# Late phase: LoRA and router product moved to plain fp32 on copied y columns, with the tail's PE order rearranged

A Trainium2 kernel in raw Bass, reviewed for correctness before it was run.

## The reference

~~~python
import numpy as np
import jax
import jax.numpy as jnp
def _softmax(x, axis=-1):
    return jax.nn.softmax(x, axis=axis)
def _gelu(x):
    return jax.nn.gelu(x, approximate=True)
def _silu(x):
    return jax.nn.silu(x)
def _sigmoid(x):
    return jax.nn.sigmoid(x)
def _layernorm(x, axis=-1, eps=1e-05):
    m = jnp.mean(x, axis=axis, keepdims=True)
    v = jnp.var(x, axis=axis, keepdims=True)
    return (x - m) / jnp.sqrt(v + eps)
def _scatter_add(tgt, idx, src, axis=0):
    return tgt.at[idx].add(src)
def _segment_sum(src, seg, n):
    return jax.ops.segment_sum(src, seg, n)
kernel_name = 'mk_flamingo_gated_d1_seqx_r8_d55453'
def setup_inputs(seed: int=0):
    np.random.seed(seed)
    _w = jnp.asarray
    def _rec_inputs():
        import jax
        import jax.numpy as jnp
        _rk = jax.random.key(seed)
        x = 7.22e-05 + 1 * jax.random.normal(jax.random.fold_in(_rk, 1), (8, 128, 512), jnp.float32)
        _lenS = 128 - jax.random.randint(jax.random.fold_in(_rk, 7), (8,), 0, max(1, 128 // 4) + 1, jnp.int32)
        _lenS2 = 128 - jax.random.randint(jax.random.fold_in(_rk, 8), (8,), 0, max(1, 128 // 4) + 1, jnp.int32)
        _ctx_4096P = jax.random.normal(jax.random.fold_in(_rk, 11), (8, 16, 512), jnp.float32)
        _ctx_4096c = jax.random.dirichlet(jax.random.fold_in(_rk, 511), 0.3 * jnp.ones((16,), jnp.float32), (8, 128))
        _ctx_4096t = jnp.einsum('bsk,bkd->bsd', _ctx_4096c, _ctx_4096P)
        _ctx_4096t = _ctx_4096t * jax.lax.rsqrt(jnp.mean(jnp.square(_ctx_4096t)) + 1e-12) * 0.953939
        ctx_4096 = 4.13588e-05 + 0.999923 * (_ctx_4096t + 0.3 * jax.random.normal(jax.random.fold_in(_rk, 611), (8, 128, 512), jnp.float32))
        _validS = jnp.arange(128)[None, :] < _lenS[:, None]
        _validS2 = jnp.arange(128)[None, :] < _lenS2[:, None]
        _causal = jnp.tril(jnp.ones((128, 128), dtype=bool))
        mask_BxSxS2_bk0 = jnp.logical_not(jnp.broadcast_to(_validS2[:, None, :], (8, 128, 128)))
        _g = jax.random.normal(jax.random.fold_in(_rk, 9001), (2, 1), jnp.float32)
        _g = jnp.sign(_g) * jnp.maximum(jnp.abs(_g), 1.0) + (_g == 0) * 1.0
        g_xattn = _g[0]
        g_ffn = _g[1]
        return (x, ctx_4096, mask_BxSxS2_bk0, g_xattn, g_ffn)
    x, ctx_4096, mask_BxSxS2_bk0, g_xattn, g_ffn = _rec_inputs()
    def _L0_xattn_setup():
        import jax, jax.numpy as jnp
        import numpy as np
        B, LQ, LK, D, H, DH = (2, 128, 128, 512, 32, 128)
        EPS = 1e-05
        def _rmsnorm(x, weight):
            var = jnp.mean(jnp.square(x), axis=-1, keepdims=True)
            return x * jax.lax.rsqrt(var + EPS) * weight
        key = jax.random.key(seed)
        ks = jax.random.split(key, 8)
        scale = 0.02
        return {'hidden_states': jax.random.normal(ks[0], (B, LQ, D), jnp.float32), 'key_value_states': jax.random.normal(ks[1], (B, LK, D), jnp.float32), 'attention_mask': jax.random.randint(ks[2], (B, LQ, LK), 0, 2) > 0, 'position_bias': jax.random.normal(ks[3], (H, LQ, LK), jnp.float32), 'ln_weight': jnp.ones((D,), jnp.float32), 'w_q': jax.random.normal(ks[4], (H * DH, D), jnp.float32) * scale, 'w_k': jax.random.normal(ks[5], (H * DH, D), jnp.float32) * scale, 'w_v': jax.random.normal(ks[6], (H * DH, D), jnp.float32) * scale, 'w_out': jax.random.normal(ks[7], (D, H * DH), jnp.float32) * scale}
    _L0_xattn_all = _L0_xattn_setup()
    _L0_xattn_in = {k: v for k, v in _L0_xattn_all.items() if k in ('position_bias', 'ln_weight', 'w_q', 'w_k', 'w_v', 'w_out')}
    del _L0_xattn_all
    def _L0_ffn_setup():
        import jax, jax.numpy as jnp
        import numpy as np
        SCALING = 32.0 / 16.0
        key = jax.random.key(seed)
        ks = jax.random.split(key, 7)
        B, T, D, O, R, E = (4, 256, 512, 512, 16, 8)
        x = jax.random.normal(ks[0], (B, T, D), dtype=jnp.float32)
        base_W = jax.random.normal(ks[1], (O, D), dtype=jnp.float32) * D ** (-0.5)
        base_b = jax.random.normal(ks[2], (O,), dtype=jnp.float32) * 0.01
        router_W = jax.random.normal(ks[3], (2 * E - 1, D), dtype=jnp.float32) * D ** (-0.5)
        router_b = jax.random.normal(ks[4], (2 * E - 1,), dtype=jnp.float32) * 0.01
        A = jax.random.normal(ks[5], (E, R, D), dtype=jnp.float32) * D ** (-0.5)
        Bm = jax.random.normal(ks[6], (E, O, R), dtype=jnp.float32) * R ** (-0.5)
        assigned_idx = 0
        others = [i for i in range(E) if i != assigned_idx]
        expert_map = jnp.array([assigned_idx] * E + others, dtype=jnp.int32)
        return {'x': x, 'base_W': base_W, 'base_b': base_b, 'router_W': router_W, 'router_b': router_b, 'A': A, 'B': Bm, 'expert_map': expert_map}
    _L0_ffn_all = _L0_ffn_setup()
    _L0_ffn_in = {k: v for k, v in _L0_ffn_all.items() if k in ('base_W', 'base_b', 'router_W', 'router_b', 'A', 'B', 'expert_map')}
    del _L0_ffn_all
    return {'x': x, 'ctx_4096': ctx_4096, 'mask_BxSxS2_bk0': mask_BxSxS2_bk0, 'g_xattn': g_xattn, 'g_ffn': g_ffn, 'L0_xattn_position_bias': _L0_xattn_in['position_bias'], 'L0_xattn_ln_weight': _L0_xattn_in['ln_weight'], 'L0_xattn_w_q': _L0_xattn_in['w_q'], 'L0_xattn_w_k': _L0_xattn_in['w_k'], 'L0_xattn_w_v': _L0_xattn_in['w_v'], 'L0_xattn_w_out': _L0_xattn_in['w_out'], 'L0_ffn_base_W': _L0_ffn_in['base_W'], 'L0_ffn_base_b': _L0_ffn_in['base_b'], 'L0_ffn_router_W': _L0_ffn_in['router_W'], 'L0_ffn_router_b': _L0_ffn_in['router_b'], 'L0_ffn_A': _L0_ffn_in['A'], 'L0_ffn_B': _L0_ffn_in['B'], 'L0_ffn_expert_map': _L0_ffn_in['expert_map']}
def reference(x, ctx_4096, mask_BxSxS2_bk0, g_xattn, g_ffn, L0_xattn_position_bias, L0_xattn_ln_weight, L0_xattn_w_q, L0_xattn_w_k, L0_xattn_w_v, L0_xattn_w_out, L0_ffn_base_W, L0_ffn_base_b, L0_ffn_router_W, L0_ffn_router_b, L0_ffn_A, L0_ffn_B, L0_ffn_expert_map):
    import jax
    import jax.numpy as jnp
    def _L0_xattn_ref(hidden_states, key_value_states, attention_mask, position_bias, ln_weight, w_q, w_k, w_v, w_out):
        import jax, jax.numpy as jnp
        import numpy as np
        B, LQ, LK, D, H, DH = (2, 128, 128, 512, 32, 128)
        EPS = 1e-05
        def _rmsnorm(x, weight):
            var = jnp.mean(jnp.square(x), axis=-1, keepdims=True)
            return x * jax.lax.rsqrt(var + EPS) * weight
        x = _rmsnorm(hidden_states, ln_weight)
        b, lq, _ = x.shape
        lk = key_value_states.shape[1]
        h_q = (x @ w_q.T).reshape(b, lq, H, DH)
        h_k = (key_value_states @ w_k.T).reshape(b, lk, H, DH)
        h_v = (key_value_states @ w_v.T).reshape(b, lk, H, DH)
        score = jnp.einsum('bqhd,bkhd->bhqk', h_q, h_k)
        score = score + position_bias[None]
        m = attention_mask[:, None]
        score = jnp.where(m, score, -jnp.inf)
        score = jax.nn.softmax(score, axis=-1)
        score = jnp.where(m, score, 0.0)
        attn = jnp.einsum('bhqk,bkhd->bqhd', score, h_v).reshape(b, lq, H * DH)
        out = attn @ w_out.T
        return hidden_states + out
    def _L0_ffn_ref(x, base_W, base_b, router_W, router_b, A, B, expert_map):
        import jax, jax.numpy as jnp
        import numpy as np
        SCALING = 32.0 / 16.0
        E = A.shape[0]
        base_out = jnp.einsum('btd,od->bto', x, base_W) + base_b
        logits = jnp.einsum('btd,nd->btn', x, router_W) + router_b
        probs = jax.nn.softmax(logits, axis=-1)
        topk_p, topk_i = jax.lax.top_k(probs, E)
        mapped = expert_map[topk_i]
        onehot = (mapped[..., None] == jnp.arange(E)).astype(x.dtype)
        w = jnp.einsum('btk,btke->bte', topk_p, onehot)
        h = jnp.einsum('btd,erd->bter', x, A)
        lora = jnp.einsum('bter,eor->bto', h * w[..., None], B) * SCALING
        return base_out + lora
    x = x + jnp.tanh(g_xattn[0]) * _L0_xattn_ref(_layernorm(x, axis=-1), ctx_4096, mask_BxSxS2_bk0, L0_xattn_position_bias, L0_xattn_ln_weight, L0_xattn_w_q, L0_xattn_w_k, L0_xattn_w_v, L0_xattn_w_out)
    x = x + jnp.tanh(g_ffn[0]) * _L0_ffn_ref(_layernorm(x, axis=-1), L0_ffn_base_W, L0_ffn_base_b, L0_ffn_router_W, L0_ffn_router_b, L0_ffn_A, L0_ffn_B, L0_ffn_expert_map)
    return x
_drawn_inputs = setup_inputs
def setup_inputs(seed=0):
    import zlib
    import numpy as np
    out = dict(_drawn_inputs(seed))
    spreads = {'L0_xattn_ln_weight': (1.0, 0.2)}
    factors = {'L0_ffn_base_b': 8.0, 'L0_ffn_router_b': 8.0}
    for name, (base, spread) in spreads.items():
        noise = np.random.default_rng([zlib.crc32(name.encode()), seed]).standard_normal(out[name].shape)
        drawn = base * np.exp(spread * noise) if base else spread * noise
        out[name] = jnp.asarray(drawn.astype(out[name].dtype))
    for name, factor in factors.items():
        out[name] = (out[name] * factor).astype(out[name].dtype)
    return out
~~~

## The kernel before

This version passed the check below.

Parts that the change does not touch are left out, as marked.

~~~python
from contextlib import ExitStack
import concourse.bass as bass
from concourse import mybir
F32 = mybir.dt.float32
F32R = mybir.dt.float32r
U8 = mybir.dt.uint8
I32 = mybir.dt.int32
ALU = mybir.AluOpType
ACT = mybir.ActivationFunctionType
AX = mybir.AxisListType
P = 128
B, S, D = 8, 128, 512
H, DH = 32, 128
DC = D // P
HALVES = 2
BH = B // HALVES
TH = BH * S
G = H // 2
JOBS = 2 * G
HU = 4
GROUPS = H // HU
UNITS = B * GROUPS
LAST = UNITS - B
PLAIN = 2
EARLY = 2
Q32 = S // 32
NR, E, R = 15, 8, 16
ER = E * R
RW = ER + 16
LN_EPS = 1e-5
RMS_EPS = 1e-5
LORA_SCALE = 2.0
MASKED = 2.0 ** 100
B11, B21, B12, B22 = 0, 1, 2, 3
X_KEPT = {B11: 0, B21: 1, B22: 2}
T1, T2, T3, T4 = 0, 1, 2, 3
A11, A12, S1, S2, S3, S4, A22, A21 = range(8)
def build(nc, x, ctxT, mask, g_xattn, g_ffn, bias, lnw, wqk, wv, wo, baseT, base_b, loraR, router_b,
          lora_B, expert_map, qk_units, p_rows, out):
    with ExitStack() as ctx:
        def psum(name, shape):
            return ctx.enter_context(nc.psum_tensor(name, shape, F32))
        def sem(name):
            return ctx.enter_context(nc.semaphore(name))
        def sb(name, shape, dt=F32):
            return ctx.enter_context(nc.sbuf_tensor(name, shape, dt))
        def loaded_and_low(name, shape):
            with ExitStack() as until_split:
                raw = until_split.enter_context(nc.sbuf_tensor(f"{name}_raw", shape, F32))
            return raw, sb(f"{name}_lo", shape, F32R)
        c_hi, c_lo = sb("c_hi", [P, 4, 2, TH], F32R), sb("c_lo", [P, 4, 2, TH], F32R)
        acc = sb("acc", [P, B, D])
        maskneg = sb("maskneg", [P, B, S])
# ... lines 54 to 80 left out
        with ExitStack() as first_phase:
            def sb_a(name, shape, dt=F32):
                return first_phase.enter_context(nc.sbuf_tensor(name, shape, dt))
            t_hi, t_lo = sb_a("t_hi", [P, 4, 2, TH], F32R), sb_a("t_lo", [P, 4, 2, TH], F32R)
            x_hi, x_lo = sb_a("x_hi", [P, 3, 2, TH], F32R), sb_a("x_lo", [P, 3, 2, TH], F32R)
            stage = sb_a("stage", [P, 4, 2, TH])
            xn = sb_a("xn", [P, 4, D])
            ct_more = sb_a("ct_more", [P, 2, 2, TH])
            w_raw = sb_a("w_raw", [P, 2, 8, 2 * DH])
            spare_a = sb_a("spare_a", [P, 3, TH])
            w_hi, w_lo = sb_a("w_hi", [P, 2, 7, 2 * DH], F32R), sb_a("w_lo", [P, 2, 7, 2 * DH], F32R)
            U1 = sb_a("U1", [P, TH])
            U2 = sb_a("U2", [P, 2, TH])
            U3 = sb_a("U3", [P, TH])
            unit_out = sb_a("unit_out", [P, 4, TH])
        V = sb("V", [P, 8, HU, DH])
        v_hi1, (v_raw1, v_lo1) = sb("v_hi1", [P, DC, HU * DH], F32R), loaded_and_low("v1", [P, DC, HU * DH])
        o_hi1, (o_raw1, o_lo1) = sb("o_hi1", [P, HU, D], F32R), loaded_and_low("o1", [P, HU, D])
        hwT_hi, hwT_lo = (sb(n, [P, BH * S], F32R)[:, :] for n in ("hwT_hi", "hwT_lo"))
        unused = sb("unused", [P, 2, D])
        v_hi0, (v_raw0, v_lo0) = sb("v_hi0", [P, DC, HU * DH], F32R), loaded_and_low("v0", [P, DC, HU * DH])
        o_hi0, (o_raw0, o_lo0) = sb("o_hi0", [P, HU, D], F32R), loaded_and_low("o0", [P, HU, D])
        qk = sb("qk", [P, 4, HU, 2, S])
        bias4 = sb("bias4", [P, 2, HU, S])
        bm = sb("bm", [P, HU, S])
        s_sb, p_exp, p_norm = sb("s_sb", [P, HU, S]), sb("p_exp", [P, HU, S]), sb("p_norm", [P, HU, S])
        out_more = sb("out_more", [P, D])
        y_ring = sb("y_ring", [P, 2, D])
        spare = sb("spare", [P, D])
        p_blocks, pT = sb("p_blocks", [P, 2, Q32, HU, 32]), sb("pT", [P, 4, Q32, HU, 32])
        x_again = sb("x_again", [P, 2, D])
        A_hi, A_lo = sb("A_hi", [P, 2, HU, S], F32R), sb("A_lo", [P, 2, HU, S], F32R)
        v_raw, v_hi, v_lo = [v_raw0, v_raw1], [v_hi0, v_hi1], [v_lo0, v_lo1]
        o_raw, o_hi, o_lo = [o_raw0, o_raw1], [o_hi0, o_hi1], [o_lo0, o_lo1]
        picked = spare[:, 0:BH * E * NR].rearrange("p (i e n) -> p i e n", i=BH, e=E)
        base_raw, w_base_hi, w_base_lo = o_raw0, o_hi0, o_lo0
        loraR_raw, loraR_hi, loraR_lo = (v[:, 0:2, :].rearrange("p c n -> p (c n)")[:, 0:DC * RW].rearrange(
            "p (c n) -> p c n", c=DC) for v in (v_raw0, v_hi0, v_lo0))
        loraB_raw, w_loraB_hi, w_loraB_lo = v_raw0[:, 2, :], v_hi0[:, 2, :], v_lo0[:, 2, :]
        Sb = psum("Sb", [P, BH, 2, S])
        Ab = psum("Ab", [P, BH, 2, S])
        Kb = psum("Kb", [P, D])
        Vb = psum("Vb", [P, D])
        QP = psum("QP", [P, TH])
        Ob = psum("Ob", [P, D])
        ld_w0 = [sem("ld_w0a"), sem("ld_w0b")]
        ld_w = [sem("ld_w0"), sem("ld_w1")]
        ld_c = [[sem(f"ld_c{k}_{c}") for c in range(2)] for k in range(4)]
        ld_x = [sem("ld_xA"), sem("ld_xB")]
        ld_lnw, ld_mask, ld_gate, ld_small = sem("ld_lnw"), sem("ld_mask"), sem("ld_gate"), sem("ld_small")
        ld_bias = sem("ld_bias")
        ld_bb = sem("ld_bb")
        ld_wv, ld_o = ([ld_c[k][c] for k in range(4)] for c in range(2))
        ld_qk = [sem(f"ld_qk{k}") for k in range(4)]
        ld_base, ld_lora, ld_loraB = sem("ld_base"), sem("ld_lora"), sem("ld_loraB")
        ld_x2 = [sem("ld_x2A"), sem("ld_x2B")]
        st = [sem(f"st{i}") for i in range(4)]
# ... lines 138 to 154 left out
        hidden_done, xn_done, xt_psum, xev_done = (sem(n) for n in ("hidden_done", "xn_done", "xt_psum", "xev_done"))
        x_hi_done, x_lo_done = sem("x_hi_done"), sem("x_lo_done")
        tanh_done, mask_done, valid_done = sem("tanh_done"), sem("mask_done"), sem("valid_done")
        wv_hi_done, wv_lo_done = sem("wv_hi_done"), sem("wv_lo_done")
        wo_hi_done, wo_lo_done = sem("wo_hi_done"), sem("wo_lo_done")
        scores_done, pv_done = sem("scores_done"), sem("pv_done")
        blocks_done, rows_done = sem("blocks_done"), sem("rows_done")
        pt_done = [sem("pt_done0"), sem("pt_done1")]
        a_hi_done, a_lo_done = sem("a_hi_done"), sem("a_lo_done")
        s_done, exp_done, bm_done = sem("s_done"), sem("exp_done"), sem("bm_done")
        max_done, rinv_done, rscale_done, norm_done = (sem(n) for n in (
            "max_done", "rinv_done", "rscale_done", "norm_done"))
        v_done, v_out = sem("v_done"), sem("v_out")
        o_done, acc_done = sem("o_done"), sem("acc_done")
        f_w_hi, f_w_lo = sem("f_w_hi"), sem("f_w_lo")
        f_u, f_x1, f_bn, f_mv = sem("f_u"), sem("f_x1"), sem("f_bn"), sem("f_mv")
        f_stat, f_rstd, f_y = sem("f_stat"), sem("f_rstd"), sem("f_y")
        f_yt, f_yhi, f_ylo = sem("f_yt"), sem("f_yhi"), sem("f_ylo")
        f_rl, f_lg, f_chain, f_exp = sem("f_rl"), sem("f_lg"), sem("f_chain"), sem("f_exp")
        f_hw, f_hwt, f_hwhi, f_hwlo = sem("f_hw"), sem("f_hwt"), sem("f_hwhi"), sem("f_hwlo")
        f_base, f_x1b, f_out, f_tb = sem("f_base"), sem("f_x1b"), sem("f_out"), sem("f_tb")
        block = ctx.enter_context(nc.Block())
        def reached(eng, s, n):
            if not isinstance(n, int) or n > 0:
                eng.wait_ge(s, n)
        def f32(ap):
            return ap.bitcast(F32)
        def tok(j):
            return slice(j * S, (j + 1) * S)
        def flat(t):
            names = "abcd"[:len(t.shape) - 1]
            return t.ap().rearrange(f"p {' '.join(names)} -> p ({' '.join(names)})")
        X = [flat(Sb)[:, 0:D], flat(Sb)[:, D:2 * D]]
        Y = flat(Ab)[:, 0:D]
        Z = [flat(Ab)[:, D:2 * D], Kb[:, :]]
# ... lines 190 to 202 left out
        def x_columns_psum(j):
            chunks = xT_bank.rearrange("p (c n) -> p c n", c=DC)
            return chunks if j < BH else chunks[:, 2:4, :]
        def c_tile(t, j, c):
            return t[:, 2 * (j // BH) + c // 2, c % 2, tok(j % BH)]
        def c_columns(t, j):
# ... lines 209 to 222 left out
        out_bank = [Ob[:, :], QP[:, :], Ob[:, :], Vb[:, :], Ob[:, :], Vb[:, :], Ob[:, :], Vb[:, :]]
        yT_bank = [QP[:, :], Kb[:, :]] * 3 + [QP[:, :], QP[:, :]]
        RL = [flat(Sb)[:, k * D:k * D + 2 * RW].rearrange("p (i n) -> p i n", i=2) for k in range(2)]
        base_bank = [flat(Ab)[:, 0:D], flat(Ab)[:, D:2 * D], Ob[:, :], Vb[:, :]]
# ... lines 227 to 231 left out
        def _(sp):
# ... lines 233 to 288 left out
            for n in range(JOBS + 1):
# ... lines 290 to 294 left out
                if n == 19:
                    for k in range(4):
                        sp.wait_ge(t_lo_done[k], 2)
                    for k in range(DC):
                        load_wv(0, 0, k)
                    for k in range(HU):
# ... lines 301 to 339 left out
            def group(g, q):
                first, last = (isinstance(g, int) and g == n for n in (0, GROUPS - 1))
                for b in range(4 if first else 0, B):
# ... lines 343 to 348 left out
                        sp.wait_ge(scores_done, B * g + b + 1)
                        load_unit(g + (b + 4) // B, (b + 4) % B)
                    load_blocks(*before)
                    if 1 <= b <= 4 and not last:
                        load_wv(g + 1, 1 - q, b - 1)
                    if b >= 5 and not last:
                        load_wo(g + 1, 1 - q, b - 5)
                    if b == 0:
                        load_wo(g, q, 3)
                    if b == (4 if first else 1) and not last:
                        load_bias(g + 1, 1 - q)
                    if first and b > 3 and b < 7:
                        store((R22, R21, R12)[b - 4], JOBS - 1)
                    if last and b == 0:
                        for j in range(2):
                            sp.dma_start(x_again[:, j, :], x[:, j, :]).then_inc(ld_x2[j], 16)
                        sp.wait_ge(v_done, LAST)
                        sp.dma_start(loraR_raw, loraR).then_inc(ld_lora, 16)
                        sp.dma_start(loraB_raw, lora_B).then_inc(ld_loraB, 16)
                    if last and b >= 2:
                        sp.wait_ge(f_u, b - 1)
                        sp.dma_start(x_again[:, b % 2, :], x[:, b, :]).then_inc(ld_x2[b % 2], 16)
                    if last and b == 5:
                        sp.wait_ge(o_done, LAST)
                        sp.dma_start(base_raw[:, :, :], baseT).then_inc(ld_base, 16)
            first_units()
            group(0, 0)
            with sp.Fori(0, GROUPS // 2 - 1) as pair:
                for k in range(2):
                    group(2 * pair + 1 + k, 1 - k)
            group(GROUPS - 1, 1)
            store_blocks(GROUPS - 1, B - 1)
            load_blocks(GROUPS - 1, B - 1)
            for j in range(B):
                sp.wait_ge(f_out, j + 1)
# ... lines 384 to 387 left out
        def _(pool):
            pool.memset(ident[:, :], 0.0).then_inc(ident_zero, 1)
            pool.memset(half_neg[:, :], -0.5).then_inc(consts_done, 1)
            pool.iota(eidx[:, :], pattern=[[1, E]], base=0, channel_multiplier=0).then_inc(consts_done, 1)
            pool.wait_ge(ident_zero, 1)
            pool.affine_select(out=ident[:, :], in_=ident[:, :], compare_op=ALU.not_equal, fill=1.0,
                               base=0, pattern=[[-1, P]], channel_multiplier=1).then_inc(ident_done, 1)
            pool.wait_ge(consts_done, 2)
            def first_weights_lo(n):
# ... lines 397 to 419 left out
            def split_wv_lo(g, q, k):
                pool.wait_ge(wv_hi_done, DC * g + k + 1)
                pool.tensor_tensor(v_lo[q][:, k, :], v_raw[q][:, k, :], f32(v_hi[q][:, k, :]),
                                   ALU.subtract).then_inc(wv_lo_done, 1)
# ... lines 424 to 427 left out
            def bias_and_mask(g, b, q):
# ... lines 429 to 433 left out
                pool.tensor_tensor(bm[:, :, :], bias4[:, q, :, :], maskneg[:, b:b + 1, :].broadcast_to([P, HU, S]),
                                   ALU.add).then_inc(bm_done, 1)
            def late_low(n, lo, raw, hi):
                pool.wait_ge(f_w_hi, n + 1)
                pool.tensor_tensor(lo, raw, f32(hi), ALU.subtract).then_inc(f_w_lo, 1)
            def late_root(j):
                h, i = j // BH, j % BH
# ... lines 441 to 443 left out
            def step(g, b, q):
                t = B * g + b
                first, last = (isinstance(g, int) and g == n for n in (0, GROUPS - 1))
                if last and b == 6:
                    late_root(0)
                if b < B - 1:
                    bias_and_mask(g, b + 1, q)
                elif not last:
                    bias_and_mask(g + 1, 0, 1 - q)
                if b < 3 and not first:
                    split_wo_lo(g, q, b + 1)
                if first and 4 <= b <= 6:
                    for k in ((0,), (1, 2), (3,))[b - 4]:
                        split_wv_lo(1, 1, k)
                elif not first and not last and 3 <= b <= 6:
                    split_wv_lo(g + 1, 1 - q, b - 3)
                if not last and b == 7:
                    split_wo_lo(g + 1, 1 - q, 0)
                if last and b == 3:
                    late_low(0, loraR_lo, loraR_raw, loraR_hi)
                if last and b == 4:
                    late_low(1, w_loraB_lo, loraB_raw, w_loraB_hi)
            for n in range(PLAIN - 1, JOBS):
                if n == G:
                    x_sum_lo(T3)
                if PLAIN <= n < JOBS - 1:
                    first_weights_lo(n + 1)
                if n in (4, 8):
                    rms_root(n // 8)
                if n in (3, 7):
                    layernorm_root(n // 7)
                if n + 1 < JOBS:
                    last_weights_lo(n + 1)
                if n == G - 1:
                    x_sum_lo(T2)
                if 22 <= n < 22 + DC:
                    split_wv_lo(0, 0, n - 22)
                if 26 <= n < 26 + HU:
                    split_wo_lo(0, 0, n - 26)
            bias_and_mask(0, 0, 0)
            bias_and_mask(0, 1, 0)
            bias_and_mask(0, 2, 0)
            bias_and_mask(0, 3, 0)
            bias_and_mask(0, 4, 0)
            for b in range(4, B):
                step(0, b, 0)
            with pool.Fori(0, GROUPS // 2 - 1) as pair:
                for k in range(2):
                    for b in range(B):
                        step(2 * pair + 1 + k, b, 1 - k)
            for b in range(B):
                step(GROUPS - 1, b, 1)
            def base_low(k):
                late_low(2 + k, w_base_lo[:, k, :], base_raw[:, k, :], w_base_hi[:, k, :])
            late_root(1)
            base_low(0)
            late_root(2)
            base_low(1)
            late_root(3)
            base_low(2)
            late_root(4)
            base_low(3)
            for j in range(5, B):
                late_root(j)
            pool.wait_ge(f_tb, 1)
            for j in range(B):
                pool.wait_ge(f_x1, j + 1)
                reached(pool, f_out, j - 1)
                if j < 2:
                    pool.wait_ge(exp_done, UNITS)
                    pool.wait_ge(s_done, UNITS)
                pool.tensor_tensor(x1b[j % 2], acc[:, j, :], row_bc[:, :], ALU.add).then_inc(f_x1b, 1)
        @block.scalar
        def _(act):
            def high(dst, src, done):
                act.activation(dst, src, ACT.Copy).then_inc(done, 1)
            def context_hi(k, c):
                act.wait_ge(ld_c[k][c], 16)
                high(c_hi[:, k, c, :], stage[:, k, c, :], c_hi_done[k])
            def plain_first_hi(n):
                if n == 0:
# ... lines 525 to 569 left out
            def unit(i, n, src):
                reached(act, st[i], 16 * n)
                act.activation(unit_out[:, i, :], src, ACT.Copy).then_inc(unit_done[i], 1)
            def plain_unit_out(i, n):
                act.wait_ge(plain_done, 4 * n + i + 1)
# ... lines 575 to 598 left out
            def x_evict(j):
                act.wait_ge(xt_psum, j + 1)
                if j == 0:
                    for k in range(4):
                        act.wait_ge(c_lo_done[k], 2)
                    act.wait_ge(t_lo_done[T4], 1)
                act.activation(c_columns(stage, j), xT_bank.rearrange("p (c n) -> p c n", c=DC),
                               ACT.Copy).then_inc(xev_done, 1)
                high(x_columns(x_hi, j), x_columns_psum(j), x_hi_done)
            def x_sum_hi(k, m):
# ... lines 609 to 619 left out
                reached(act, o_done, u - 1)
                high(A_hi[:, r, :, :], a_bank(r), a_hi_done)
            def exponentials(u):
                act.wait_ge(max_done, u + 1)
                reached(act, norm_done, u)
                for i in range(HU):
                    last = act.activation(p_exp[:, i, :], s_sb[:, i, :], ACT.Exp, bias=negmax[:, i:i + 1],
                                          accum_out=rowsum[:, i:i + 1])
                last.then_inc(exp_done, 1)
            def v_evict(u, b):
                act.wait_ge(v_done, u + 1)
                reached(act, pv_done, u - 7)
                act.activation(V[:, b % 8, :, :], heads(v_bank(u, b)), ACT.Copy).then_inc(v_out, 1)
            def late_high(hi, raw):
                high(hi, raw, f_w_hi)
            def y_hi(j):
                act.wait_ge(f_yt, j + 1)
                high(c_columns(c_hi, j), yT_bank[j].rearrange("p (c n) -> p c n", c=DC), f_yhi)
            def step(g, b, q):
                t = B * g + b
                first, last = (isinstance(g, int) and g == n for n in (0, GROUPS - 1))
                if not (first and b < 4):
                    attention_hi(t - 4, b % 2)
                v_evict(t, b)
                if first and b == 6:
                    split_wv_hi(1, 1, 3)
                exponentials(t)
                if b < 3 and not first:
                    split_wo_hi(g, q, b + 1)
                if first and 4 <= b <= 5:
                    for k in ((0,), (1, 2))[b - 4]:
                        split_wv_hi(1, 1, k)
                elif not first and not last and 3 <= b <= 6:
                    split_wv_hi(g + 1, 1 - q, b - 3)
                if not last and b == 7:
                    split_wo_hi(g + 1, 1 - q, 0)
                if last and b == 3:
                    act.wait_ge(ld_lora, 16)
                    late_high(loraR_hi, loraR_raw)
                if last and b == 4:
                    act.wait_ge(ld_loraB, 16)
                    late_high(w_loraB_hi, loraB_raw)
                if last and b == 7:
                    act.wait_ge(ld_base, 16)
                    late_high(w_base_hi[:, 0, :], base_raw[:, 0, :])
            plain_first_hi(0)
            context_hi(B11, 0)
            context_hi(B11, 1)
            context_hi(B21, 0)
            context_hi(B21, 1)
            plain_last_hi(0)
            for k in (B12, B22):
                context_hi(k, 0)
                context_hi(k, 1)
            plain_first_hi(1)
            plain_last_hi(1)
# ... lines 676 to 688 left out
            for n in range(PLAIN, JOBS + 1):
# ... lines 690 to 732 left out
                if n == 3:
                    act.wait_ge(ld_gate, 32)
                    act.activation(tgate[:, :], gate[:, :], ACT.Tanh).then_inc(tanh_done, 1)
                if 22 <= n < 22 + DC:
                    split_wv_hi(0, 0, n - 22)
                if 26 <= n < 26 + HU:
# ... lines 739 to 762 left out
            for k in (1, 2, 3):
                late_high(w_base_hi[:, k, :], base_raw[:, k, :])
            attention_hi(UNITS - 3, 1)
            y_hi(0)
# ... lines 767 to 780 left out
        def _(dve):
            def low(dst, src, hi, done):
                dve.tensor_tensor(dst, src, f32(hi), ALU.subtract).then_inc(done, 1)
            def context_lo(k, c):
                dve.wait_ge(c_hi_done[k], c + 1)
                low(c_lo[:, k, c, :], stage[:, k, c, :], c_hi[:, k, c, :], c_lo_done[k])
            def plain_first_lo(n):
                dve.wait_ge(w0_hi, 3 * n + 1)
# ... lines 789 to 948 left out
            def y(j):
                h, i = j // BH, j % BH
                dve.wait_ge(f_rstd, j + 1)
                reached(dve, f_yt, j - 1)
                dve.tensor_scalar(y_ring[:, j % 2, :], acc[:, j, :], mv[:, h, i, 0:1], rstd[:, h, i:i + 1],
                                  ALU.subtract, ALU.mult).then_inc(f_y, 1)
            def y_lo(j):
                dve.wait_ge(f_yhi, j + 1)
                low(c_columns(c_lo, j), yT_bank[j].rearrange("p (c n) -> p c n", c=DC), c_columns(c_hi, j), f_ylo)
            def step(g, b, q):
                t = B * g + b
# ... lines 960 to 1056 left out
                if n == 22:
                    router_constants()
            normalise(2, 2)
            transpose_blocks(2, 2)
            scores(3, 3)
            normalise(3, 3)
            transpose_blocks(3, 3)
            for b in range(4, B):
                step(0, b, 0)
            with dve.Fori(0, GROUPS // 2 - 1) as pair:
                for k in range(2):
                    for b in range(B):
                        step(2 * pair + 1 + k, b, 1 - k)
            for b in range(B):
                step(GROUPS - 1, b, 1)
            def logits(h):
                for k in range(2):
                    dve.wait_ge(f_rl, 2 * h + k + 1)
                    bc = rb_bc[:, :].rearrange("p (a n) -> p a n", a=1).broadcast_to([P, 2, NR])
                    tick(dve.tensor_tensor(lg[:, 2 * k:2 * k + 2, :], RL[k][:, :, ER:ER + NR], bc, ALU.add))
                tick(dve.tensor_reduce(lmax[:, :], lg[:, :, :], AX.X, ALU.max))
                top = lmax[:, :].rearrange("p (b o) -> p b o", o=1).broadcast_to([P, BH, NR])
                dve.tensor_tensor(lg[:, :, :], lg[:, :, :], top, ALU.subtract).then_inc(f_lg, 1)
            def route(h):
                dve.wait_ge(f_exp, h + 1)
                tick(dve.tensor_reduce(lsum[:, :], le[:, :, :], AX.X, ALU.add))
                tick(dve.reciprocal(lrec[:, :], lsum[:, :]))
                inv = lrec[:, :].rearrange("p (b o) -> p b o", o=1).broadcast_to([P, BH, NR])
                tick(dve.tensor_tensor(probs[:, :, :], le[:, :, :], inv, ALU.mult))
                for i in range(BH):
                    ins = dve.max(top8[:, i, :], probs[:, i, :])
                tick(ins)
                for i in range(BH):
                    ins = dve.match_replace(rest[:, i, :], top8[:, i, :], probs[:, i, :], 0.0)
                tick(ins)
# ... lines 1092 to 1098 left out
                for i in range(BH):
                    w = we[:, i, :].rearrange("p (e o) -> p e o", o=1).broadcast_to([P, E, R])
                    ins = dve.tensor_tensor(hw[:, i, :].rearrange("p (e r) -> p e r", e=E),
                                            RL[i // 2][:, i % 2, 0:ER].rearrange("p (e r) -> p e r", e=E), w, ALU.mult)
                ins.then_inc(f_hw, 1)
            def hw_lo(h):
# ... lines 1105 to 1157 left out
        def _(pe):
            def product(dst, w_hi, w_lo, m_hi, m_lo, start, stop):
                pe.matmul(dst, w_lo, m_hi, start=start, stop=False)
                pe.matmul(dst, w_hi, m_lo, start=False, stop=False)
# ... lines 1162 to 1170 left out
            def kept(n, k):
                if n < G:
                    return c_hi[:, k, :, :], c_lo[:, k, :, :]
                return x_hi[:, X_KEPT[k], :, :], x_lo[:, X_KEPT[k], :, :]
            def kept_ready(n):
# ... lines 1176 to 1180 left out
            def plain(n):
                for i, (m, half) in enumerate(((0, 0), (1, 0), (0, 1), (1, 1))):
# ... lines 1183 to 1186 left out
                    for pair in range(2):
                        a, k = ((A11, A12), (S1, A22))[m][pair], 2 * half + pair
                        for c in range(2):
                            if n == 0 and m == 0:
                                pe.wait_ge(c_lo_done[k], c + 1)
                            cols = slice(c * DH, (c + 1) * DH)
                            last = product(plain_bank[n][i], w_hi[:, n, a, cols], w_lo[:, n, a, cols],
                                           c_hi[:, k, c, :], c_lo[:, k, c, :], pair == 0 and c == 0,
                                           pair == 1 and c == 1)
                    last.then_inc(plain_done, 1)
# ... lines 1197 to 1239 left out
            def x_transpose(j):
# ... lines 1241 to 1245 left out
                reached(pe, x_lo_done, j)
                for c in range(DC):
                    last = pe.transpose(xT_bank[:, c * P:(c + 1) * P], xn_at[j % BH][:, c * P:(c + 1) * P],
                                        ident[:, :])
                last.then_inc(xt_psum, 1)
            def v_half(u, g, b, q, k):
                if k == 0:
                    reached(pe, v_out, u - 1)
                    if b == 0:
                        pe.wait_ge(wv_lo_done, DC * (g + 1))
                    if isinstance(u, int) and u == 0:
                        pe.wait_ge(unit_done[R11], JOBS)
                    if isinstance(u, int) and u == 1:
                        pe.wait_ge(c12_done, J(JOBS - 1))
                for c in (2 * k, 2 * k + 1):
                    made = product(v_bank(u, b), c_tile(c_hi, b, c), c_tile(c_lo, b, c),
                                   v_hi[q][:, c, :], v_lo[q][:, c, :], c == 0, c == DC - 1)
                if k == 1:
                    made.then_inc(v_done, 1)
            def out_half(u, g, b, q, k):
# ... lines 1266 to 1280 left out
                for h in (2 * k, 2 * k + 1):
                    made = product(out_bank[b] if late else o_bank(b), A_hi[:, b % 2, h, :], A_lo[:, b % 2, h, :],
                                   o_hi[q][:, h, :], o_lo[q][:, h, :], h == 0, h == HU - 1)
                if k == 1:
# ... lines 1285 to 1304 left out
                for h in range(HU):
                    last = pe.matmul(a_bank(b)[:, h, :].rearrange("p (i r) -> p i r", i=Q32), V[:, b, h, :],
                                     pT[:, b % 4, :, h, :], start=True, stop=True)
                last.then_inc(pv_done, 1)
            def y_transpose(j):
                pe.wait_ge(f_y, j + 1)
                if j == 0:
                    pe.wait_ge(f_x1, 2)
                elif j == 1:
                    pe.wait_ge(v_out, UNITS)
                else:
                    pe.wait_ge(f_ylo, 7 if j == 7 else j - 1)
                for c in range(DC):
                    last = pe.transpose(yT_bank[j][:, c * P:(c + 1) * P], y_ring[:, j % 2, c * P:(c + 1) * P],
                                        ident[:, :])
                last.then_inc(f_yt, 1)
            def lora_and_router(j):
                pe.wait_ge(f_w_lo, 1)
                if j == 0:
                    pe.wait_ge(s_done, UNITS)
                if j == BH:
                    pe.wait_ge(f_hw, 1)
                pe.wait_ge(f_ylo, j + 1)
                for c in range(DC):
                    last = product(RL[j % BH // 2][:, j % 2, :], c_tile(c_hi, j, c), c_tile(c_lo, j, c),
                                   loraR_hi[:, c, :], loraR_lo[:, c, :], c == 0, c == DC - 1)
                if j % 2:
                    last.then_inc(f_rl, 1)
            def step(g, b, q):
                t = B * g + b
                first, last = (isinstance(g, int) and g == n for n in (0, GROUPS - 1))
                before = (t - 5, g, b - 5, q) if b >= 5 else (t - 5, g - 1, b + 3, 1 - q)
                after = (t + 1, g, b + 1, q) if b < B - 1 else (t + 1, g + 1, 0, 1 - q)
                ends = last and b == B - 1
                scores(t, g, b)
                if not ends:
                    v_half(*after, 0)
                if not (first and b < 5):
                    out_half(*before, 0)
                if not ends:
                    v_half(*after, 1)
                if not (first and b < 5):
                    out_half(*before, 1)
                apply_probs(t - 3, *((g, b - 3) if b >= 3 else (g - 1, b + 5)))
            for n in range(PLAIN):
# ... lines 1350 to 1372 left out
            v_half(1, 0, 1, 0, 1)
            scores(3, 0, 3)
            for b in (2, 3):
                v_half(b, 0, b, 0, 0)
                v_half(b, 0, b, 0, 1)
            apply_probs(0, 0, 0)
            v_half(4, 0, 4, 0, 0)
            v_half(4, 0, 4, 0, 1)
            for b in range(4, B):
                step(0, b, 0)
            with pe.Fori(0, GROUPS // 2 - 1) as pair:
                for k in range(2):
                    for b in range(B):
                        step(2 * pair + 1 + k, b, 1 - k)
            for b in range(B):
                step(GROUPS - 1, b, 1)
            def base(j):
                pe.wait_ge(f_w_lo, 6)
                pe.wait_ge(f_ylo, j + 1)
                if j == 0:
                    pe.wait_ge(a_lo_done, UNITS)
                if j in (2, 3):
                    pe.wait_ge(f_x1, 5 + j)
                reached(pe, f_out, j - BH + 1)
                for c in range(DC):
                    product(base_bank[j % BH], c_tile(c_hi, j, c), c_tile(c_lo, j, c),
                            w_base_hi[:, c, :], w_base_lo[:, c, :], c == 0, False)
            def hw_transpose(h):
                pe.wait_ge(f_hw, h + 1)
                pe.wait_ge(f_ylo, 6)
                reached(pe, f_hwlo, h)
                for i in range(BH):
                    last = pe.transpose(hwT_bank[:, tok(i)], hw[:, i, :], ident[:, :])
                last.then_inc(f_hwt, 1)
            def lora_out(j):
                i = j % BH
                pe.wait_ge(f_hwlo, j // BH + 1)
                pe.wait_ge(f_w_lo, 2)
                product(base_bank[i], hwT_hi[:, tok(i)], hwT_lo[:, tok(i)], w_loraB_hi, w_loraB_lo,
                        False, True).then_inc(f_base, 1)
            late_out(3)
            apply_probs(UNITS - 3, GROUPS - 1, B - 3)
            y_transpose(0)
            late_out(4)
            apply_probs(UNITS - 2, GROUPS - 1, B - 2)
            y_transpose(1)
            lora_and_router(0)
            late_out(5)
            apply_probs(UNITS - 1, GROUPS - 1, B - 1)
            y_transpose(2)
            lora_and_router(1)
            late_out(6)
            y_transpose(3)
            lora_and_router(2)
            late_out(7)
            y_transpose(4)
            lora_and_router(3)
            base(0)
            y_transpose(5)
            base(1)
            y_transpose(6)
            hw_transpose(0)
            base(2)
            lora_out(0)
            lora_out(1)
            y_transpose(7)
            lora_and_router(4)
            lora_and_router(5)
            base(3)
            lora_out(2)
            lora_out(3)
            lora_and_router(6)
            lora_and_router(7)
            base(4)
            base(5)
            hw_transpose(1)
            base(6)
            lora_out(4)
            lora_out(5)
            base(7)
            lora_out(6)
            lora_out(7)
_INPUTS = ["x", "ctxT", "mask", "g_xattn", "g_ffn", "bias", "lnw", "wqk", "wv", "wo", "baseT", "base_b",
           "loraR", "router_b", "lora_B", "expert_map"]
def kernel(x, ctx_4096, mask_BxSxS2_bk0, g_xattn, g_ffn, L0_xattn_position_bias, L0_xattn_ln_weight,
           L0_xattn_w_q, L0_xattn_w_k, L0_xattn_w_v, L0_xattn_w_out, L0_ffn_base_W, L0_ffn_base_b,
           L0_ffn_router_W, L0_ffn_router_b, L0_ffn_A, L0_ffn_B, L0_ffn_expert_map):
    import numpy as np
    import concourse.bacc as bacc
    from concourse.bass_utils import run_bass_kernel_spmd
    def by_chunk(w):
        return np.asarray(w).reshape(-1, DC, P).transpose(2, 1, 0)
    def heads(w, n):
        return np.asarray(w).reshape(H // n, n * DH, DC, P).transpose(0, 3, 2, 1)
    def head_pairs(w):
        a = heads(w, 1).reshape(G, 2, P, 2, 2 * DH)
# ... lines 1469 to 1471 left out
    given = {
# ... lines 1473 to 1483 left out
        "base_b": np.asarray(L0_ffn_base_b).reshape(1, D),
        "loraR": np.concatenate([by_chunk(np.asarray(L0_ffn_A).reshape(ER, D)), by_chunk(L0_ffn_router_W),
                                 np.zeros((P, DC, 1), np.float32)], axis=2),
        "router_b": np.asarray(L0_ffn_router_b).reshape(1, NR),
        "lora_B": np.asarray(L0_ffn_B).transpose(0, 2, 1).reshape(ER, D),
# ... lines 1489 to 1492 left out
    args = [nc.dram_tensor(n, given[n].shape, mybir.dt.from_np(given[n].dtype), kind="ExternalInput").ap()
            for n in _INPUTS]
    args.append(nc.dram_tensor("qk_units", (2 * GROUPS, P, BH, 2 * HU, S), F32, kind="Internal").ap())
    args.append(nc.dram_tensor("p_rows", (2, P, Q32, HU * 32), F32, kind="Internal").ap())
    args.append(nc.dram_tensor("out", (P, B, D), F32, kind="ExternalOutput").ap())
# ... lines 1498 to 1501 left out
~~~

## The change

The LoRA-down and router product used three float32r matmuls per chunk on split operands, which needed a high and low split of the weights and made the PE wait for the low half of y. The new version has the scalar engine copy each transposed y tile out of PSUM into a four-slot fp32 ring, `y_cols`. The PE then multiplies those tiles directly with the unsplit `loraR_all`. Splitting the router weights disappears, semaphore counts are renumbered, and the PE tail is regrouped so that the base products and LoRA outputs of the first half come before the second half's router work.

~~~diff
--- before.py
+++ after.py
@@ -96,9 +96,9 @@
         V = sb("V", [P, 8, HU, DH])
         v_hi1, (v_raw1, v_lo1) = sb("v_hi1", [P, DC, HU * DH], F32R), loaded_and_low("v1", [P, DC, HU * DH])
         o_hi1, (o_raw1, o_lo1) = sb("o_hi1", [P, HU, D], F32R), loaded_and_low("o1", [P, HU, D])
         hwT_hi, hwT_lo = (sb(n, [P, BH * S], F32R)[:, :] for n in ("hwT_hi", "hwT_lo"))
-        unused = sb("unused", [P, 2, D])
+        y_cols01 = sb("y_cols01", [P, 2, DC, S])
         v_hi0, (v_raw0, v_lo0) = sb("v_hi0", [P, DC, HU * DH], F32R), loaded_and_low("v0", [P, DC, HU * DH])
         o_hi0, (o_raw0, o_lo0) = sb("o_hi0", [P, HU, D], F32R), loaded_and_low("o0", [P, HU, D])
         qk = sb("qk", [P, 4, HU, 2, S])
         bias4 = sb("bias4", [P, 2, HU, S])
@@ -109,14 +109,15 @@
         spare = sb("spare", [P, D])
         p_blocks, pT = sb("p_blocks", [P, 2, Q32, HU, 32]), sb("pT", [P, 4, Q32, HU, 32])
         x_again = sb("x_again", [P, 2, D])
         A_hi, A_lo = sb("A_hi", [P, 2, HU, S], F32R), sb("A_lo", [P, 2, HU, S], F32R)
+        y_cols23 = sb("y_cols23", [P, 2, DC, S])
+        y_cols = [t[:, k, :, :] for t in (y_cols01, y_cols23) for k in range(2)]
         v_raw, v_hi, v_lo = [v_raw0, v_raw1], [v_hi0, v_hi1], [v_lo0, v_lo1]
         o_raw, o_hi, o_lo = [o_raw0, o_raw1], [o_hi0, o_hi1], [o_lo0, o_lo1]
         picked = spare[:, 0:BH * E * NR].rearrange("p (i e n) -> p i e n", i=BH, e=E)
         base_raw, w_base_hi, w_base_lo = o_raw0, o_hi0, o_lo0
-        loraR_raw, loraR_hi, loraR_lo = (v[:, 0:2, :].rearrange("p c n -> p (c n)")[:, 0:DC * RW].rearrange(
-            "p (c n) -> p c n", c=DC) for v in (v_raw0, v_hi0, v_lo0))
+        loraR_all = v_raw0[:, 0:2, :].rearrange("p c n -> p (c n)")[:, 0:DC * RW].rearrange("p (c n) -> p c n", c=DC)
         loraB_raw, w_loraB_hi, w_loraB_lo = v_raw0[:, 2, :], v_hi0[:, 2, :], v_lo0[:, 2, :]
         Sb = psum("Sb", [P, BH, 2, S])
         Ab = psum("Ab", [P, BH, 2, S])
         Kb = psum("Kb", [P, D])
@@ -168,9 +169,9 @@
         o_done, acc_done = sem("o_done"), sem("acc_done")
         f_w_hi, f_w_lo = sem("f_w_hi"), sem("f_w_lo")
         f_u, f_x1, f_bn, f_mv = sem("f_u"), sem("f_x1"), sem("f_bn"), sem("f_mv")
         f_stat, f_rstd, f_y = sem("f_stat"), sem("f_rstd"), sem("f_y")
-        f_yt, f_yhi, f_ylo = sem("f_yt"), sem("f_yhi"), sem("f_ylo")
+        f_yt, f_ycols, f_yhi, f_ylo = sem("f_yt"), sem("f_ycols"), sem("f_yhi"), sem("f_ylo")
         f_rl, f_lg, f_chain, f_exp = sem("f_rl"), sem("f_lg"), sem("f_chain"), sem("f_exp")
         f_hw, f_hwt, f_hwhi, f_hwlo = sem("f_hw"), sem("f_hwt"), sem("f_hwhi"), sem("f_hwlo")
         f_base, f_x1b, f_out, f_tb = sem("f_base"), sem("f_x1b"), sem("f_out"), sem("f_tb")
         block = ctx.enter_context(nc.Block())
@@ -362,9 +363,9 @@
                     if last and b == 0:
                         for j in range(2):
                             sp.dma_start(x_again[:, j, :], x[:, j, :]).then_inc(ld_x2[j], 16)
                         sp.wait_ge(v_done, LAST)
-                        sp.dma_start(loraR_raw, loraR).then_inc(ld_lora, 16)
+                        sp.dma_start(loraR_all, loraR).then_inc(ld_lora, 16)
                         sp.dma_start(loraB_raw, lora_B).then_inc(ld_loraB, 16)
                     if last and b >= 2:
                         sp.wait_ge(f_u, b - 1)
                         sp.dma_start(x_again[:, b % 2, :], x[:, b, :]).then_inc(ld_x2[b % 2], 16)
@@ -458,12 +459,10 @@
                 elif not first and not last and 3 <= b <= 6:
                     split_wv_lo(g + 1, 1 - q, b - 3)
                 if not last and b == 7:
                     split_wo_lo(g + 1, 1 - q, 0)
-                if last and b == 3:
-                    late_low(0, loraR_lo, loraR_raw, loraR_hi)
                 if last and b == 4:
-                    late_low(1, w_loraB_lo, loraB_raw, w_loraB_hi)
+                    late_low(0, w_loraB_lo, loraB_raw, w_loraB_hi)
             for n in range(PLAIN - 1, JOBS):
                 if n == G:
                     x_sum_lo(T3)
                 if PLAIN <= n < JOBS - 1:
@@ -493,9 +492,9 @@
                         step(2 * pair + 1 + k, b, 1 - k)
             for b in range(B):
                 step(GROUPS - 1, b, 1)
             def base_low(k):
-                late_low(2 + k, w_base_lo[:, k, :], base_raw[:, k, :], w_base_hi[:, k, :])
+                late_low(1 + k, w_base_lo[:, k, :], base_raw[:, k, :], w_base_hi[:, k, :])
             late_root(1)
             base_low(0)
             late_root(2)
             base_low(1)
@@ -633,8 +632,11 @@
             def late_high(hi, raw):
                 high(hi, raw, f_w_hi)
             def y_hi(j):
                 act.wait_ge(f_yt, j + 1)
+                reached(act, f_rl, j - 3)
+                act.activation(y_cols[j % 4], yT_bank[j].rearrange("p (c n) -> p c n", c=DC),
+                               ACT.Copy).then_inc(f_ycols, 1)
                 high(c_columns(c_hi, j), yT_bank[j].rearrange("p (c n) -> p c n", c=DC), f_yhi)
             def step(g, b, q):
                 t = B * g + b
                 first, last = (isinstance(g, int) and g == n for n in (0, GROUPS - 1))
@@ -652,11 +654,8 @@
                 elif not first and not last and 3 <= b <= 6:
                     split_wv_hi(g + 1, 1 - q, b - 3)
                 if not last and b == 7:
                     split_wo_hi(g + 1, 1 - q, 0)
-                if last and b == 3:
-                    act.wait_ge(ld_lora, 16)
-                    late_high(loraR_hi, loraR_raw)
                 if last and b == 4:
                     act.wait_ge(ld_loraB, 16)
                     late_high(w_loraB_hi, loraB_raw)
                 if last and b == 7:
@@ -1070,9 +1069,9 @@
             for b in range(B):
                 step(GROUPS - 1, b, 1)
             def logits(h):
                 for k in range(2):
-                    dve.wait_ge(f_rl, 2 * h + k + 1)
+                    dve.wait_ge(f_rl, BH * h + 2 * k + 2)
                     bc = rb_bc[:, :].rearrange("p (a n) -> p a n", a=1).broadcast_to([P, 2, NR])
                     tick(dve.tensor_tensor(lg[:, 2 * k:2 * k + 2, :], RL[k][:, :, ER:ER + NR], bc, ALU.add))
                 tick(dve.tensor_reduce(lmax[:, :], lg[:, :, :], AX.X, ALU.max))
                 top = lmax[:, :].rearrange("p (b o) -> p b o", o=1).broadcast_to([P, BH, NR])
@@ -1318,19 +1317,18 @@
                     last = pe.transpose(yT_bank[j][:, c * P:(c + 1) * P], y_ring[:, j % 2, c * P:(c + 1) * P],
                                         ident[:, :])
                 last.then_inc(f_yt, 1)
             def lora_and_router(j):
-                pe.wait_ge(f_w_lo, 1)
                 if j == 0:
+                    pe.wait_ge(ld_lora, 16)
                     pe.wait_ge(s_done, UNITS)
                 if j == BH:
                     pe.wait_ge(f_hw, 1)
-                pe.wait_ge(f_ylo, j + 1)
+                pe.wait_ge(f_ycols, j + 1)
                 for c in range(DC):
-                    last = product(RL[j % BH // 2][:, j % 2, :], c_tile(c_hi, j, c), c_tile(c_lo, j, c),
-                                   loraR_hi[:, c, :], loraR_lo[:, c, :], c == 0, c == DC - 1)
-                if j % 2:
-                    last.then_inc(f_rl, 1)
+                    last = pe.matmul(RL[j % BH // 2][:, j % 2, :], y_cols[j % 4][:, c, :], loraR_all[:, c, :],
+                                     start=c == 0, stop=c == DC - 1)
+                last.then_inc(f_rl, 1)
             def step(g, b, q):
                 t = B * g + b
                 first, last = (isinstance(g, int) and g == n for n in (0, GROUPS - 1))
                 before = (t - 5, g, b - 5, q) if b >= 5 else (t - 5, g - 1, b + 3, 1 - q)
@@ -1386,9 +1384,9 @@
                         step(2 * pair + 1 + k, b, 1 - k)
             for b in range(B):
                 step(GROUPS - 1, b, 1)
             def base(j):
-                pe.wait_ge(f_w_lo, 6)
+                pe.wait_ge(f_w_lo, 5)
                 pe.wait_ge(f_ylo, j + 1)
                 if j == 0:
                     pe.wait_ge(a_lo_done, UNITS)
                 if j in (2, 3):
@@ -1406,9 +1404,9 @@
                 last.then_inc(f_hwt, 1)
             def lora_out(j):
                 i = j % BH
                 pe.wait_ge(f_hwlo, j // BH + 1)
-                pe.wait_ge(f_w_lo, 2)
+                pe.wait_ge(f_w_lo, 1)
                 product(base_bank[i], hwT_hi[:, tok(i)], hwT_lo[:, tok(i)], w_loraB_hi, w_loraB_lo,
                         False, True).then_inc(f_base, 1)
             late_out(3)
             apply_probs(UNITS - 3, GROUPS - 1, B - 3)
@@ -1430,20 +1428,16 @@
             base(0)
             y_transpose(5)
             base(1)
             y_transpose(6)
+            base(2)
             hw_transpose(0)
-            base(2)
-            lora_out(0)
-            lora_out(1)
+            base(3)
+            for j in range(BH):
+                lora_out(j)
             y_transpose(7)
-            lora_and_router(4)
-            lora_and_router(5)
-            base(3)
-            lora_out(2)
-            lora_out(3)
-            lora_and_router(6)
-            lora_and_router(7)
+            for j in range(BH, B):
+                lora_and_router(j)
             base(4)
             base(5)
             hw_transpose(1)
             base(6)
~~~

## The check

The check is the build for the chip, then a run in the instruction-level simulator with its race detector on. The run must end, and the outputs must be finite and agree with the reference within bounds. The ways it can end:

A. it passes
B. a data race: two accesses to the same memory (SBUF, PSUM or DRAM) that nothing orders, a PSUM bank conflict among them
C. a semaphore race: a wait that different increments can meet, or an increment or clear that is not ordered with a wait and can change what the wait sees
D. deadlock or hang: instructions wait on each other for ever, whether the build finds the cycle, the simulator stops, or the run times out
E. NaN or inf turns up in an output or on the way
F. wrong values: finite, but they differ from the reference by more than the check allows
G. a read of memory that was never written or still holds another tile's data, or an access out of bounds
H. the build refuses the kernel: no space, an operand or instruction that the hardware rules do not allow, or a check of the builder such as low-precision accumulation
I. the chip stops the program with an error

## The review, before the run

**SBUF space and aliasing.** `y_cols01` is 2·4·128 fp32, 4 KiB, exactly the size of `unused`, so the offsets of everything after it stay put. `y_cols23` adds 4 KiB at the end. The second-phase tensors from `V` to `A_lo` sum to 148 KiB, so they now reach 152 KiB. The first-phase tensors that share this space sum to 154 KiB, so the peak does not grow.

`y_cols01` lies over the last 4 KiB of `x_lo`, and `y_cols23` over slots 1 and 2 of `unit_out`. The PE's last reads of `x_lo` precede `f_yt`. The stores from `unit_out` must be complete before the qk loads that feed the scores. Both are ordered before `y_hi`.

**Weights.** `loraR_all` is in `v_raw0[:, 0:2, :]`, which shares bytes with `v_lo0`. The in-place low split of those chunks is gone, so the raw values survive. The split of loraB touches only chunk 2. The DMA waits for `v_done` at LAST = 56, the last use of buffer 0. The PE waits `ld_lora` 16 at j = 0, and its program order covers later j. The 576 values needed fit in 1024.

**f_w_hi and f_w_lo.** There are now five increments each: loraB, then base 0 to 3. `late_low(0…)` waits for 1, and `late_low(1 + k…)` waits for 2 + k, at most 5. `base` waits for 5 and `lora_out` for 1. All match.

**f_rl.** One increment per j, eight in all. `BH * h + 2 * k + 2` gives 2, 4, 6, 8, so each RL bank is read only after both of its tiles. Rewriting the RL banks is still held by `f_hw` 1.

**y_cols ring.** `reached(act, f_rl, j - 3)` makes y_hi(4) wait for lora(0), and so on to y_hi(7) for lora(3). Those matmuls precede the matching y_transpose on the PE, so there is no cycle. `f_ycols` orders the write before the read, and each slot is written whole.

**PSUM yT banks.** ACT now reads each bank twice. The next transpose waits on `f_ylo`, which follows `f_yhi`, which is on the second ACT read. For y_transpose(6) and (7) the first read is covered only by ACT's order. The kernel already relies on that in `x_evict` and in `exponentials`. DVE reads the bank only after `f_yhi`, so ACT and DVE do not collide.

**PE reordering, the least trusted place.** base(2) now precedes hw_transpose(0) and needs `f_x1` ≥ 7. y_transpose(6), earlier still, already needs y(6) and hence x1(6). base(3) now precedes lora_out(0) and y_transpose(7), and needs `f_x1` ≥ 8.

A hang would need DVE to wait for f_base before x1(7). The final sum needs `f_x1b`, and Pool produces x1b(0) only after late_root(7), which needs x1(7)'s statistics. The old order could therefore not have ended unless x1(7) came first on DVE.

lora_out(0) preceded y_transpose(7) before as well, so ACT and DVE must already handle hwT(0) before y 7. lora_out(2) and (3) need nothing beyond `f_hwlo` 1. The second half's router work needs only `f_hw` 1 and `f_ycols` up to 8. base(4) still waits for `f_out` 1.

The open base groups are in Ab's two banks, Ob and Vb. The hw transpose waits `f_ylo` 6, which fits Kb. Sb holds the router output. No start flag hits another open group; the Trainium skill's PSUM page makes clearing per bank the concern.

**Matmul.** Operands are fp32 [128,128] and [128,144], output 144 columns in one bank. `apply_probs` already runs plain `pe.matmul` on fp32 tiles. Precision should be no worse than the three-product form, so top-8 choices should not move in a way that matters.

**Residual risk.** A wait on `f_rl` or `f_w_lo` in lines not shown that was not renumbered, or an ACT or DVE order not shown that breaks the argument above.

A 87%, B 4%, C 1%, D 4%, E 0.5%, F 2%, G 0.5%, H 1%, I 0%.

Forecast: A.

## The result

The version passed the check. It also gave the right result on a Trainium2 chip.

## An earlier try

An earlier version of this change deadlocked:

~~~text
DeadlockException: Deadlock detected!
simulate(): machine quiescent with 10 timeline(s) still parked — deadlock:
  core 0 I-1017: parked on SemWait { wait: SyncWait { sync_type: semaphore, id: 246, ant_name: Some("f_out"), wait_mode: sem_ge_imm, wait_value: Some(1), wait_reg: None }, receive_overhead_ns: 0 }
  core 0 I-1428: parked on SemWait { wait: SyncWait { sync_type: semaphore, id: 246, ant_name: Some("f_out"), wait_mode: sem_ge_imm, wait_value: Some(1), wait_reg: None }, receive_overhead_ns: 35 }
  core 0 I-1430: parked on DeviceAcquire { device: Engine { engine: Pool, component: WAIT_STAGE }, role: OTHER, parts: DeviceParts { mask: 65535, mode: 0 } }
  core 0 I-2978: parked on SemWait { wait: SyncWait { sync_type: semaphore, id: 236, ant_name: Some("f_rl"), wait_mode: sem_ge_imm, wait_value: Some(5), wait_reg: None }, receive_overhead_ns: 8 }
  core 0 I-2979: parked on DeviceAcquire { device: Engine { engine: Activation, component: WAIT_STAGE }, role: OTHER, parts: DeviceParts { mask: 65535, mode: 0 } }
  core 0 I-2981: parked on DeviceAcquire { device: Engine { engine: Activation, component: WAIT_STAGE }, role: OTHER, parts: DeviceParts { mask: 65535, mode: 0 } }
[cut]
~~~

From that version to this one:

~~~diff
--- before.py
+++ after.py
@@ -91,31 +91,33 @@
             w_hi, w_lo = sb_a("w_hi", [P, 2, 7, 2 * DH], F32R), sb_a("w_lo", [P, 2, 7, 2 * DH], F32R)
             U1 = sb_a("U1", [P, TH])
             U2 = sb_a("U2", [P, 2, TH])
             U3 = sb_a("U3", [P, TH])
             unit_out = sb_a("unit_out", [P, 4, TH])
         V = sb("V", [P, 8, HU, DH])
         v_hi1, (v_raw1, v_lo1) = sb("v_hi1", [P, DC, HU * DH], F32R), loaded_and_low("v1", [P, DC, HU * DH])
         o_hi1, (o_raw1, o_lo1) = sb("o_hi1", [P, HU, D], F32R), loaded_and_low("o1", [P, HU, D])
         hwT_hi, hwT_lo = (sb(n, [P, BH * S], F32R)[:, :] for n in ("hwT_hi", "hwT_lo"))
-        y_cols = sb("y_cols", [P, 2, DC, S])
+        y_cols01 = sb("y_cols01", [P, 2, DC, S])
         v_hi0, (v_raw0, v_lo0) = sb("v_hi0", [P, DC, HU * DH], F32R), loaded_and_low("v0", [P, DC, HU * DH])
         o_hi0, (o_raw0, o_lo0) = sb("o_hi0", [P, HU, D], F32R), loaded_and_low("o0", [P, HU, D])
         qk = sb("qk", [P, 4, HU, 2, S])
         bias4 = sb("bias4", [P, 2, HU, S])
         bm = sb("bm", [P, HU, S])
         s_sb, p_exp, p_norm = sb("s_sb", [P, HU, S]), sb("p_exp", [P, HU, S]), sb("p_norm", [P, HU, S])
         out_more = sb("out_more", [P, D])
         y_ring = sb("y_ring", [P, 2, D])
         spare = sb("spare", [P, D])
         p_blocks, pT = sb("p_blocks", [P, 2, Q32, HU, 32]), sb("pT", [P, 4, Q32, HU, 32])
         x_again = sb("x_again", [P, 2, D])
         A_hi, A_lo = sb("A_hi", [P, 2, HU, S], F32R), sb("A_lo", [P, 2, HU, S], F32R)
+        y_cols23 = sb("y_cols23", [P, 2, DC, S])
+        y_cols = [t[:, k, :, :] for t in (y_cols01, y_cols23) for k in range(2)]
         v_raw, v_hi, v_lo = [v_raw0, v_raw1], [v_hi0, v_hi1], [v_lo0, v_lo1]
         o_raw, o_hi, o_lo = [o_raw0, o_raw1], [o_hi0, o_hi1], [o_lo0, o_lo1]
         picked = spare[:, 0:BH * E * NR].rearrange("p (i e n) -> p i e n", i=BH, e=E)
         base_raw, w_base_hi, w_base_lo = o_raw0, o_hi0, o_lo0
         loraR_all = v_raw0[:, 0:2, :].rearrange("p c n -> p (c n)")[:, 0:DC * RW].rearrange("p (c n) -> p c n", c=DC)
         loraB_raw, w_loraB_hi, w_loraB_lo = v_raw0[:, 2, :], v_hi0[:, 2, :], v_lo0[:, 2, :]
         Sb = psum("Sb", [P, BH, 2, S])
         Ab = psum("Ab", [P, BH, 2, S])
         Kb = psum("Kb", [P, D])
@@ -625,20 +627,20 @@
                 last.then_inc(exp_done, 1)
             def v_evict(u, b):
                 act.wait_ge(v_done, u + 1)
                 reached(act, pv_done, u - 7)
                 act.activation(V[:, b % 8, :, :], heads(v_bank(u, b)), ACT.Copy).then_inc(v_out, 1)
             def late_high(hi, raw):
                 high(hi, raw, f_w_hi)
             def y_hi(j):
                 act.wait_ge(f_yt, j + 1)
-                reached(act, f_rl, j - 1)
-                act.activation(y_cols[:, j % 2, :, :], yT_bank[j].rearrange("p (c n) -> p c n", c=DC),
+                reached(act, f_rl, j - 3)
+                act.activation(y_cols[j % 4], yT_bank[j].rearrange("p (c n) -> p c n", c=DC),
                                ACT.Copy).then_inc(f_ycols, 1)
                 high(c_columns(c_hi, j), yT_bank[j].rearrange("p (c n) -> p c n", c=DC), f_yhi)
             def step(g, b, q):
                 t = B * g + b
                 first, last = (isinstance(g, int) and g == n for n in (0, GROUPS - 1))
                 if not (first and b < 4):
                     attention_hi(t - 4, b % 2)
                 v_evict(t, b)
                 if first and b == 6:
@@ -1317,19 +1319,19 @@
                 last.then_inc(f_yt, 1)
             def lora_and_router(j):
                 if j == 0:
                     pe.wait_ge(ld_lora, 16)
                     pe.wait_ge(s_done, UNITS)
                 if j == BH:
                     pe.wait_ge(f_hw, 1)
                 pe.wait_ge(f_ycols, j + 1)
                 for c in range(DC):
-                    last = pe.matmul(RL[j % BH // 2][:, j % 2, :], y_cols[:, j % 2, c, :], loraR_all[:, c, :],
+                    last = pe.matmul(RL[j % BH // 2][:, j % 2, :], y_cols[j % 4][:, c, :], loraR_all[:, c, :],
                                      start=c == 0, stop=c == DC - 1)
                 last.then_inc(f_rl, 1)
             def step(g, b, q):
                 t = B * g + b
                 first, last = (isinstance(g, int) and g == n for n in (0, GROUPS - 1))
                 before = (t - 5, g, b - 5, q) if b >= 5 else (t - 5, g - 1, b + 3, 1 - q)
                 after = (t + 1, g, b + 1, q) if b < B - 1 else (t + 1, g + 1, 0, 1 - q)
                 ends = last and b == B - 1
                 scores(t, g, b)
~~~

## Why

**Ring depth against the PE order.** This is the place the earlier try decides. In code order the PE tail runs `y_transpose(6)`, `base(2)`, `hw_transpose(0)`, `base(3)`, the four `lora_out(j)`, `y_transpose(7)`, and only then `lora_and_router(4)`.

In the earlier try `y_cols` had two slots, and ACT's `y_hi(j)` had `reached(act, f_rl, j - 1)`. The dump shows a wait on `f_rl` for value 5. `logits` waits only for 2, 4, 6 and 8, and j - 1 = 5 gives j = 6, so the waiter is `y_hi(6)`.

The fifth increment of `f_rl` comes from `lora_and_router(4)`, which stands behind `y_transpose(7)`. That transpose waits `f_ylo` for 7, by `7 if j == 7 else j - 1`. The seventh `f_ylo` is `y_lo(6)`, which waits `f_yhi` for 7, the last act of `y_hi(6)`. So `y_hi(6)` waits for a product that sits behind a transpose that waits for `y_hi(6)`.

With four slots the line is `reached(act, f_rl, j - 3)`. `y_hi(6)` now waits for 3 and `y_hi(7)` for 4, supplied by `lora_and_router(2)` and `(3)`. Both stand before `y_transpose(5)` on the PE, so the cycle is gone. The diff between the two versions holds nothing else, so the depth is what cured the hang.

The old PE order also had `y_transpose(7)` before `lora_and_router(4)`, so on paper two slots would have hung there too (not run). Three slots would ask 4 of `y_hi(6)` and 5 of `y_hi(7)`. On paper that closes no cycle here, because nothing between `y_transpose(7)` and `lora_and_router(4)` needs `y_hi(7)` (not run).

**Slot reuse and fill.** Slot j % 4 is overwritten only after `f_rl` reaches j - 3, which is the end of `lora_and_router(j - 4)`. The read is ordered by `pe.wait_ge(f_ycols, j + 1)`.

**Semaphore renumbering.** `f_rl` now counts once per j, eight in all. `BH * h + 2 * k + 2` gives 2, 4, 6, 8, so each wait covers both tiles of one bank. Leaving `2 * h + k + 1` would have let `logits` read a bank before its second tile, or any tile, was done. `f_w_lo` has five increments: loraB, then four base chunks. `base` waits for 5; the old 6 would never have come.

**Weights.** `loraR_all` lies in `v_raw0`, which shares its bytes with `v_lo0`. The raw values survive because, in that buffer, the late low splits now touch only chunk 2 (`w_loraB_lo`). The load waits `sp.wait_ge(v_done, LAST)`, and the first reader waits `pe.wait_ge(ld_lora, 16)`.

**PSUM under the transposes.** ACT reads each yT bank twice, and `f_yhi` sits on the second read. `y_transpose(6)` and `(7)` reuse QP on `f_ylo` alone, so the copy is covered by ACT's order. The race detector accepted this.

**Not settled.** The dump is cut, so it does not show which PE instruction was parked; an earlier stop at `lora_out(0)` is possible if ACT's split of hwT follows `y_hi(6)` in lines left out. No timing is shown, so the gain is unknown.

## On a chip

A simulator pass leaves open how the version behaves on silicon. For this version the result states that it also gave the right values on a Trainium2 chip. Nothing shown says how many chip runs were made.

## The review in hindsight

The forecast was right. The step that decided it is in the ring paragraph: "Those matmuls precede the matching y_transpose on the PE, so there is no cycle." It set the product each `y_hi` waits for against the PE's program order, and that relation is the one the earlier try broke.

One real weakness is the ranking. The review gave the least trust to the order of base(2), base(3) and `hw_transpose(0)`. The earlier try shows that the ring depth was the delicate number. The review never set `f_ylo` 7 at `y_transpose(7)` beside `lora_and_router(4)`, so it did not show how shallow a ring would still hang.

The argument that x1(7) must come early on DVE fits the earlier dump. Its two waits on `f_out` for 1 match SP's first store and Pool's `x1b` at j = 2. Pool reaches that only after `late_root(7)`. The dump does not name the engines of those two waits, so this is support, not proof.

## What to carry to other kernels

When a new ring buffer sits between two engines, write down for each slot reuse which consumer trip frees it. Then check that this trip stands, in the consumer's program order, before anything that waits on the producer's blocked trip. Here two slots hung and four passed with every other line the same. When a semaphore is renumbered, list all its increments and recompute every wait, as with `f_rl` and `f_w_lo`.
